# A change to a kernel

A Trainium2 kernel in raw Bass. Each change is traced through the code before it is run; then its result is given, and at the end why.

## The inputs

The reference program's inputs, by name, type and shape:

~~~text
x: float32 [6250, 256]
src: int32 [100000]
dst: int32 [100000]
edge_attr_3: float32 [100000, 3]
L0_gnn_W: float32 [256, 256]
L0_gnn_a_src: float32 [8, 32]
L0_gnn_a_dst: float32 [8, 32]
L0_gnn_edge_W: float32 [256, 3]
L0_gnn_edge_b: float32 [256]
L0_gnn_bias: float32 [256]
L0_mix_w_norm1: float32 [256]
L0_mix_w_qkv: float32 [256, 768]
L0_mix_w_out: float32 [256, 256]
L0_mix_b_out: float32 [256]
L0_mix_w_norm2: float32 [256]
L0_ffn_Wg: float32 [8, 256]
L0_ffn_bg: float32 [8]
L0_ffn_W1: float32 [8, 1024, 256]
L0_ffn_b1: float32 [8, 1024]
L0_ffn_W2: float32 [8, 256, 1024]
L0_ffn_b2: float32 [8, 256]
~~~

## The kernel

This version passes the check below. Parts that the changes do not touch are left out, as marked.

~~~python
from contextlib import ExitStack
import numpy as np
import concourse.bass as bass
from concourse import mybir
ALU = mybir.AluOpType
ACT = mybir.ActivationFunctionType
AX = mybir.AxisListType
F32 = mybir.dt.float32
BF16 = mybir.dt.bfloat16
I32 = mybir.dt.int32
P = 128
D = 256
KC = D // P
HEADS = 8
HD = D // HEADS
N = 6250
NT = 50
NP = NT * P
LAST = N // P
LAST_ROWS = N - LAST * P
HC = D + 2 * HEADS
HW = HD + 1
HX = HEADS * HW
# ... lines 24 to 26 left out
ET = 784
NS = 440
SG = 4
QUAD = 4
TILES = 2 * QUAD
# ... lines 32 to 39 left out
SUM_BANKS = 8
# ... lines 41 to 47 left out
RANGES = P // HEADS
# ... lines 49 to 53 left out
SLOTS = max(2 * NS, AHEAD + ET)
SRC_ROWS = 112
# ... lines 56 to 58 left out
class Pieces:
    def __init__(self, home):
        self.home, self.at = home, 0
    def take(self, words, dtype=F32):
        lo, self.at = self.at, self.at + words
        assert self.at <= self.home.shape[1]
        part = self.home[:, lo:self.at]
        return part if dtype is F32 else part.bitcast(dtype)
# ... lines 67 to 76 left out
            def _(pool):
                for s in used:
                    pool.sem_clear(s)
    ctx.callback(clear)
def semaphores(nc, ctx):
    made = []
    def sem(name):
        made.append(ctx.enter_context(nc.semaphore(name)))
        return made[-1]
    clear_after(nc, ctx, made)
    return sem
# ... lines 88 to 92 left out
        block = ctx.enter_context(nc.Block())
        @block.gpsimd
        def _(pool):
            step = Steps()
            nc.gpsimd.memset(c.ident[:], 0.0).then_inc(pool_step, 1)
            pool.wait_ge(pool_step, step.last())
            nc.gpsimd.affine_select(out=c.ident[:], in_=c.ident[:], compare_op=ALU.not_equal, fill=1.0,
                                    base=0, pattern=[[-1, P]], channel_multiplier=1).then_inc(pool_step, 1)
            pool.wait_ge(pool_step, step.last())
            nc.gpsimd.memset(c.ones[:], 1.0)
            nc.gpsimd.memset(c.zeros[:], 0.0)
            nc.gpsimd.memset(c.no_node[:], 0.0).then_inc(pool_step, 1)
            pool.wait_ge(pool_step, step.last())
            nc.gpsimd.iota(c.no_node[:, XW - 1:XW], [[0, 1]], base=N, channel_multiplier=1,
                           allow_small_or_imprecise_dtypes=True)
            nc.gpsimd.memset(c.minus_half[:], -0.5)
            nc.gpsimd.iota(c.lane[:], [[0, 1]], base=0, channel_multiplier=1, allow_small_or_imprecise_dtypes=True)
            nc.gpsimd.iota(c.lane16[:], [[1, P]], base=0, channel_multiplier=0,
                           allow_small_or_imprecise_dtypes=True)
# ... lines 112 to 117 left out
def pipeline(eng, n, stages, unroll=2, straight=0):
# ... lines 119 to 145 left out
    done(V.scalar_tensor_tensor(out=var[:], in0=var[:], scalar=1.0 / D, in1=half[:], op0=ALU.mult, op1=ALU.add))
def front(nc, c, io, wall, ms, r1, x_all, hrows, htab, xTtab, xntab, wparts, src, dst_i, attr, first_node, steps,
          block_row, tile_row, dst_in, attr_in, spare, dl, keys):
    with ExitStack() as ctx:
        sb = lambda name, shape, dt=F32: ctx.enter_context(nc.sbuf_tensor(name, shape, dt))
        sem = semaphores(nc, ctx)
        R = 4
# ... lines 153 to 165 left out
        middle, part, count = (small.take(NT) for _ in range(3))
        ci, lo, hi, steps_i = (small.take(NT, I32) for _ in range(4))
# ... lines 168 to 183 left out
        tiles_ready, blocks_ready, stored = sem("tiles_ready"), sem("blocks_ready"), sem("stored")
# ... lines 185 to 187 left out
        hrow_ready, rows_ready = sem("hrow_ready"), sem("rows_ready")
        xn_out, xT_out, h_out = ([sem(f"{n}_out{s}") for s in range(R)] for n in ("xn", "xT", "h"))
        chunk = lambda n: slice(n * CT, (n + 1) * CT)
        block = ctx.enter_context(nc.Block())
# ... lines 192 to 280 left out
            def done(ins):
                ins.then_inc(plan_step, 1)
                dve.wait_ge(plan_step, step.last())
# ... lines 284 to 410 left out
        def _(pe):
# ... lines 412 to 428 left out
            def project(t, s, i):
                pe.wait_ge(xT_ready, t + 1)
                if again(t, R):
                    pe.wait_ge(hrow_ready, t - R + 1)
                    pe.wait_ge(rows_ready, t - R + 1)
# ... lines 434 to 437 left out
            def sum_counts(t, s, i):
                if t == PLAN_AT:
                    pe.wait_ge(counted, COUNTED + 1)
                    nc.tensor.matmul(c.ps[1][:, 0:NT], c.ones[:], part, start=True, stop=True).then_inc(summed, 1)
            pipeline(pe, NT, [(2, project), (0, transpose_x), (0, sum_counts)], R, straight=NT)
            pe.wait_ge(src_ready, 1)
            for j in range(SRC_COLS):
                lo = j % 4 * SRC_ROWS
# ... lines 446 to 449 left out
        def _(act):
            act.wait_ge(blocks_cast, 1)
            act.wait_ge(middle_ready, 1)
            def count_sign(b):
# ... lines 454 to 456 left out
                nc.scalar.activation(signs[:, b % 2, :], all_blocks, ACT.Sign, bias=middle[:, b:b + 1], scale=-1.0,
                                     accum_out=part[:, b:b + 1]).then_inc(signed, 1)
# ... lines 459 to 476 left out
def gather_rows(nc, g, slot, htab, src, msg, gathered):
    for k in range(TILES):
        t = g * TILES + k
        nc.gpsimd.indirect_dma_start(msg[:, slot, k, :], None, htab,
                                     bass.IndirectOffsetOnAxis(ap=src[:, t:t + 1], axis=0)).then_inc(gathered, 16)
def keep_rows(nc, act, g, first, mtab, msg, alpha, rows_in, rows_out, collected):
    s, n = (g - first) % RING, (g - first) // RING
    act.wait_ge(rows_in[s], 16 * TILES * (n + 1))
    act.dma_start(mtab[:, g * TILES:(g + 1) * TILES, :], msg[:, s, :, :]).then_inc(rows_out[s], 16)
    nc.scalar.copy(alpha[:, (AHEAD + g * TILES) * HEADS:(AHEAD + (g + 1) * TILES) * HEADS].rearrange(
# ... lines 487 to 493 stand in the diff
        rows_in = gather_semaphores(c, RING)
        rows_out = [sem(f"early_out{s}") for s in range(RING)]
        collected = sem("early_collected")
        R = 4
        xT, qk = sb("xT2", [P, R, D]), sb("qk", [P, R, 2 * D])
        neg, pos = sb("neg", [P, 2, 2 * D]), sb("pos", [P, 2, 2 * D])
# ... lines 500 to 502 left out
            sem("proj2_made"), sem("neg_ready"), sem("v_ready"), sem("exp_ready"), sem("qk_ready"))
# ... lines 504 to 529 stand in the diff
                if again(t, R):
                    sp.wait_ge(proj_made, t - R + 1)
                sp.dma_start(xT[:, s, :], xTtab[bass.ds(t * P, P), :]).then_inc(xT_in[s], 16)
            def store(t, s, i):
                sp.wait_ge(qk_ready, t + 1)
                sp.dma_start(qtab[bass.ds(t * P, P), :], qk[:, s, 0:D]).then_inc(q_out[s], 16)
            def store_split(t, s, i):
                if t % 8 != 7 or t // 8 >= SG:
                    return
                g = t // 8
                sp.wait_ge(split_ready, g + 1)
# ... lines 541 to 560 stand in the diff
        def _(pool):
            for q in range(EARLY):
                if q >= RING:
                    pool.wait_ge(rows_out[q % RING], 16 * (q // RING))
                    pool.wait_ge(collected, q - RING + 1)
                gather_rows(nc, q, q % RING, htab, src, msg, rows_in[q % RING])
        @block.vector
        def _(dve):
            V, step = nc.vector, Steps()
            def done(ins):
                ins.then_inc(plan_step, 1)
                dve.wait_ge(plan_step, step.last())
            V.memset(v[:, :, :, P:P + 1], 1.0).then_inc(one_ready, 1)
            def negative_part(t, s, i):
# ... lines 575 to 579 left out
                V.tensor_scalar(neg[:, s % 2, :], qk_ps[s % 2][:], 0.0, None, ALU.min).then_inc(neg_ready, 1)
            def feature_map(t, s, i):
                dve.wait_ge(exp_ready, t + 1)
                if again(t, R):
                    if not (isinstance(t, int) and t - R >= LAST):
                        dve.wait_ge(kv_used, t - R + 1)
                    dve.wait_ge(q_out[s], 16 * i)
                V.tensor_tensor(qk[:, s, :], pos[:, s % 2, :], neg[:, s % 2, :], ALU.add).then_inc(qk_ready, 1)
            def split_attr(t, s, i):
# ... lines 589 to 594 left out
                cut = lambda n: split[:, g % 2, n, :, e * P:(e + 1) * P]
                left = attr_rest.rearrange("p (c e) -> p c e", c=4)
                a = attr[:, j, :].rearrange("p (c e) -> p c e", c=4)
                done(V.tensor_copy(cut(0), a))
                done(V.tensor_tensor(left, a, cut(0), ALU.subtract))
                done(V.tensor_copy(cut(1), left))
# ... lines 601 to 626 stand in the diff
                pe.wait_ge(xT_in[s], 16 * (i + 1))
                if again(t, 2):
                    pe.wait_ge(exp_ready, t - 1)
                for out, lo, n in ((v_ps[s % 2], COL_V, D), (qk_ps[s % 2][:, :], COL_QK, 2 * D)):
                    for k in range(KC):
                        last = nc.tensor.matmul(out, xT[:, s, k * P:(k + 1) * P], wall[:, k, lo:lo + n],
                                                start=(k == 0), stop=(k == KC - 1))
                last.then_inc(proj_made, 1)
            def sum_kv(t, s, i):
                first, last = (t == 0, t == LAST) if isinstance(t, int) else (False, False)
                rows = LAST_ROWS if last else P
                pe.wait_ge(qk_ready, t + 1)
                pe.wait_ge(v_ready, t + 1)
                if isinstance(t, int) and t > LAST:
                    return
                for m in range(KC):
                    made = nc.tensor.matmul(kv_ps[:, m, :], qk[0:rows, s, D + m * P:D + (m + 1) * P], v[0:rows, s, m, :],
# ... lines 644 to 655 stand in the diff
                act.wait_ge(proj_made, t + 1)
                if again(t, R):
                    act.wait_ge(kv_used, t - R + 1)
# ... lines 659 to 667 left out
            def keep(t, s, i):
                for q in range(EARLY):
                    if t == min(NT - 1, 3 * q + 5):
                        keep_rows(nc, act, q, 0, mtab, msg, alpha, rows_in, rows_out, collected)
# ... lines 672 to 725 stand in the diff
                                                         skip_runtime_bounds_check_because=PLANNED)
    return blocks
def load_tiles(nc, eng, tile_row, q):
    _, tiles = nc.values_load_multi_w_load_instructions(tile_row[0:1, bass.ds(q * QUAD, QUAD)], engines=[eng],
# ... lines 730 to 734 left out
def spread_turns():
    turns = []
    for q in range(NQ):
        turn = max(q + 1, keep_turn(min(q, NG - 1)))
        while turns.count(turn) >= 2:
            turn += 1
# ... lines 741 to 778 stand in the diff
        sem = semaphores(nc, ctx)
        R = RING
        att = sb("att_cols", [P, R, QUAD * 2 * P], BF16)
# ... lines 782 to 797 left out
        key_before = sb("key_before", [P, SG])
        keys_in, cut_step, cut_stored, cut_in = sem("keys_in"), sem("cut_step"), sem("cut_stored"), sem("cut_in")
        b_full = sb("b_full", [P, D])
# ... lines 801 to 806 stand in the diff
        att_zero = sem("att_cols_zero")
        h_out = [sem(f"h2_out{s}") for s in range(2)]
# ... lines 809 to 811 left out
        block = ctx.enter_context(nc.Block())
# ... lines 813 to 821 left out
        def _(sp):
            sp.wait_ge(b_zero, 1)
            sp.dma_start(b_full[0:1, :], b_out.rearrange("(o d) -> o d", o=1)).then_inc(b_in, 16)
            def load(q, s, i):
                if again(q, R):
                    sp.wait_ge(enc_made, QUAD * (q - R + 1))
# ... lines 828 to 834 left out
            def load_q(t, s, i):
                if again(t, 2):
                    sp.wait_ge(qz_ready, t - 1)
                sp.dma_start(q2[:, s, :], qtab[bass.ds(t * P, P), :]).then_inc(q_in[s], 16)
            def load_xn(t, s, i):
                if again(t, 2):
                    sp.wait_ge(h_ready, t - 1)
                sp.dma_start(xn2[:, s, :], xntab[bass.ds(t * P, P), :]).then_inc(xn_in[s], 16)
# ... lines 843 to 848 stand in the diff
            sp.wait_ge(att_zero, 1)
            pipeline(sp, NQ, [(-2, load), (-2, mix_tile(load_q), NM), (1, mix_tile(load_xn), NM),
# ... lines 851 to 854 left out
        def _(pool):
            for g in range(EARLY, NG):
                n = g - EARLY
                if n >= R:
                    pool.wait_ge(rows_out[n % R], 16 * (n // R))
                    pool.wait_ge(collected, n - R + 1)
                gather_rows(nc, g, n % R, htab, src, msg, rows_in[n % R])
        @block.tensor
        def _(pe):
# ... lines 864 to 891 left out
            def transpose_q(t, s, i):
                pe.wait_ge(qz_ready, t + 1)
                if again(t, 1):
                    pe.wait_ge(qT_ready, t)
                for k in range(KC):
# ... lines 897 to 902 stand in the diff
                for m in range(KC):
                    for k in range(KC):
                        nc.tensor.matmul(att_ps[:, m, :], qT[:, s, k * P:(k + 1) * P], mix[:, k, m * P:(m + 1) * P],
                                         start=(k == 0), stop=False)
                    last = nc.tensor.matmul(att_ps[:, m, :], c.ones[:], b_full[:, m * P:(m + 1) * P],
# ... lines 908 to 912 left out
        def _(act):
# ... lines 914 to 918 left out
            def matches(q):
                act.wait_ge(away_ready, q + 1)
                if q >= 2:
                    act.wait_ge(hdst_made, QUAD * (q - 1))
                nc.scalar.activation(onehotT[:, q % 2, :, :].rearrange("p k e -> p (k e)"), away[:], ACT.Relu,
                                     bias=c.ones[:, 0:1], scale=-1.0).then_inc(onehotT_ready, 1)
# ... lines 925 to 941 left out
            def squares(t, s, i):
# ... lines 943 to 945 left out
                nc.scalar.activation(squared[:], h[:, s, :], ACT.Square,
                                     accum_out=ss[:, bass.ds(t, 1)]).then_inc(ss_ready, 1)
            def keep(T, s, i):
# ... lines 949 to 951 left out
            def spread_s_src(T, s, i):
                for q in range(NQ):
                    if turns[q] == T:
# ... lines 955 to 960 left out
                        for k in range(QUAD):
                            nc.scalar.copy(s_src[:, q % SPREAD, 2 * k:2 * k + 2, :].rearrange("p e h -> p (e h)"),
                                           alpha[:, bass.ds((tiles[k] + AHEAD) * HEADS, 2 * HEADS)]).then_inc(spread, 1)
            def fetch_cuts(q, s, i):
# ... lines 965 to 968 left out
                if q == 44:
                    act.wait_ge(cut_stored, 16)
                    for h in range(HEADS):
                        rows = cut[h * RANGES:(h + 1) * RANGES, :]
# ... lines 973 to 987 left out
        def _(dve):
# ... lines 989 to 1010 left out
            def close(T, s, i):
                for q in range(NQ):
                    if turns[q] + 2 == T:
                        dve.wait_ge(red_ready, QUAD * (q + 1))
                        dve.wait_ge(spread, QUAD * (q + 1))
                        r = red[:, q % SPREAD, :, :]
                        mine = alpha[:, q * TILES * HEADS:(q + 1) * TILES * HEADS].rearrange("p (k h) -> p k h", k=TILES)
                        V.tensor_tensor(r, r, s_src[:, q % SPREAD, :, :], ALU.add).then_inc(sum_step, 1)
                        dve.wait_ge(sum_step, q + 1)
# ... lines 1020 to 1025 stand in the diff
                V.tensor_reduce(den[:], heads(qprod[:]), AX.X, ALU.add).then_inc(q_step, 1)
                dve.wait_ge(q_step, 4 * t + 2)
# ... lines 1028 to 1033 left out
                V.tensor_tensor(heads(qz[:, s, :]), heads(q2[:, s, :]),
                                z[:].unsqueeze(2).broadcast_to([P, HEADS, HD]), ALU.mult).then_inc(qz_ready, 1)
# ... lines 1036 to 1042 left out
            def find_cuts(q, s, i):
# ... lines 1044 to 1051 left out
                V.tensor_scalar(cut_rows, cut_rows, -FAR, None, ALU.mult).then_inc(cut_step, 1)
            pipeline(dve, NQ, [(0, mix_tile(normalise_q), NM), (3, mix_tile(add_residual), NM),
                               (0, close, turns[-1] + 3), (1, score), (0, find_cuts)], R, straight=NQ)
def softmax_numerators(nc, c, cut, cuts_within, alpha, a, most, ss, mtab, tile_row, msg, rows_in):
    with ExitStack() as ctx:
        sb = lambda name, shape, dt=F32: ctx.enter_context(nc.sbuf_tensor(name, shape, dt))
        sem = semaphores(nc, ctx)
# ... lines 1059 to 1061 left out
        ordered, turned, copied, step_sem = (
# ... lines 1063 to 1067 left out
        block = ctx.enter_context(nc.Block())
# ... lines 1069 to 1072 left out
        def _(sp):
            for q in range(RING):
                load_rows(nc, sp, q, q, mtab, tile_row, msg, rows_in)
        @block.gpsimd
        def _(pool):
            nc.gpsimd.tensor_scalar(ss[:], ss[:], 1.0 / D, RMS_EPS, ALU.mult, ALU.add).then_inc(ms_ready, 1)
            pool.wait_ge(ms_ready, 1)
            nc.gpsimd.tensor_tensor(ss[:], ss[:], c.minus_half[:].broadcast_to([P, NN]), ALU.pow)
        @block.tensor
        def _(pe):
# ... lines 1083 to 1094 left out
            for d in range(2):
                pe.wait_ge(ends_ready, d + 1)
                lo = d * P
# ... lines 1098 to 1111 left out
        def _(act):
            def order(n):
                g0, w = groups[n]
                nc.scalar.copy(top[:, g0 * P:(g0 + w) * P].rearrange("p (t h g) -> p t h g", t=w, g=RANGES),
                               by_range[:, g0:g0 + w]).then_inc(ordered, 1)
            order(0)
            order(1)
            for n, (g0, w) in enumerate(groups):
                if n + 2 < len(groups):
                    order(n + 2)
                act.wait_ge(turned, n + 1)
                nc.scalar.copy(a[:, g0 * P:(g0 + w) * P], c.ps[n % 4][:, 0:w * P]).then_inc(copied, 1)
            for n, (g0, w) in enumerate(groups):
                act.wait_ge(back, n + 1)
                nc.scalar.activation(by_range[:, g0:g0 + w],
                                     c.ps[n % 4][:, 0:w * P].rearrange("p (t h g) -> p t h g", t=w, g=RANGES),
                                     ACT.Exp, scale=-1.0).then_inc(exp_ready, 1)
        @block.vector
        def _(dve):
            V, step = nc.vector, Steps()
            def done(ins):
                ins.then_inc(step_sem, 1)
                dve.wait_ge(step_sem, step.last())
# ... lines 1135 to 1137 left out
            for n, (g0, w) in enumerate(groups):
                lo, hi = g0 * P, (g0 + w) * P
# ... lines 1140 to 1165 left out
def load_rows(nc, sp, q, s, mtab, tile_row, msg, rows_in, made=None):
# ... lines 1167 to 1173 left out
        sb = lambda name, shape, dt=F32: ctx.enter_context(nc.sbuf_tensor(name, shape, dt))
        sem = semaphores(nc, ctx)
        R = RING
# ... lines 1177 to 1179 left out
        plan = sb("bank_plan_used", [1, 4, NS + 1], I32)
# ... lines 1181 to 1191 left out
        block = ctx.enter_context(nc.Block())
        bank = lambda b: c.banks[:, bass.ds(b, 1), 0:HX].rearrange("p o n -> p (o n)")
        NM = 2 * NN
        @block.sync
        def _(sp):
            sp.dma_start(plan[:], bank_plan).then_inc(plan_in, 16)
            for j, row in enumerate((bias, w_norm2)):
                sp.dma_start(rows_sb[:, j, :], row.rearrange("(o d) -> o d", o=1).broadcast_to([P, D])
                             ).then_inc(setup_in, 16)
            def load(q, s, i):
                if again(q, R):
                    load_rows(nc, sp, q, s, mtab, tile_row, msg, rows_in, (sums_made, QUAD * (q - R + 1)))
            def load_hx(t, s, i):
                if again(t, 2):
                    sp.wait_ge(y_ready, t - 1)
                for buf, table in ((h, ytab), (x2, x)):
                    sp.dma_start(buf[:, s, :], table[bass.ds(t * P, P), :]).then_inc(hx_in[s], 16)
            def store(t, s, i):
                sp.wait_ge(y_ready, t + 1)
                sp.dma_start(ytab[bass.ds(t * P, P), :], y[:, s, :]).then_inc(y_out[s], 16)
            pipeline(sp, NQ, [(0, load), (0, mix_tile(load_hx), NM), (4, mix_tile(store), NM)], R)
            for s in range(2):
                sp.wait_ge(y_out[s], 16 * len(range(s, NN, 2)))
        half = acc.shape[1] // 2
        @block.gpsimd
        def _(pool):
            nc.gpsimd.memset(acc[:, half:, 0:HX], 0.0).then_inc(zeroed, 1)
            pool.wait_ge(setup_in, 32)
            def add_bias(t, s, i):
                pool.wait_ge(hx_in[s], 32 * (i + 1))
                nc.gpsimd.tensor_tensor(x2[:, s, :], x2[:, s, :], rows_sb[:, 0, :], ALU.add).then_inc(x2_ready, 1)
            pipeline(pool, NN, [(0, add_bias)])
# ... lines 1224 to 1318 left out
MT = (TOPK * N + EXPERTS * (P - 1)) // P
# ... lines 1320 to 1331 left out
        sb = lambda name, shape, dt=F32: ctx.enter_context(nc.sbuf_tensor(name, shape, dt))
        sem = semaphores(nc, ctx)
# ... lines 1334 to 1368 left out
        turned, nT_ready, gate_made = sem("nT_made"), sem("nT_ready"), sem("gate_made")
# ... lines 1370 to 1374 left out
        block = ctx.enter_context(nc.Block())
# ... lines 1376 to 1527 left out
            def done(ins):
                ins.then_inc(step_sem, 1)
                dve.wait_ge(step_sem, step.last())
# ... lines 1531 to 1643 left out
def run_experts(nc, c, xs, out, space, w1, w1_in, w2, w2_in, b1t, b2, expert_row, row_of_tile):
    with ExitStack() as ctx:
        sb = lambda name, shape, dt=F32: ctx.enter_context(nc.sbuf_tensor(name, shape, dt))
        sem = semaphores(nc, ctx)
        R = 4
# ... lines 1649 to 1662 left out
        block = ctx.enter_context(nc.Block())
# ... lines 1664 to 1667 left out
        def _(sp):
            sp.dma_start(bias1[:], b1t).then_inc(bias_in, 16)
            sp.dma_start(bias2.rearrange("p e d -> p (e d)"),
                         b2.rearrange("e d -> (e d)").rearrange("(o n) -> o n", o=1).broadcast_to([P, EXPERTS * D])
                         ).then_inc(bias_in, 16)
            def load(t, s, i):
                row = sp.value_load(row_of_tile[0:1, bass.ds(t, 1)], min_val=0, max_val=NO_TILE)
                if again(t, R):
                    sp.wait_ge(y_ready, t - R + 1)
                sp.dma_start(x[:, s, :], xs[bass.ds(row, P), :]).then_inc(x_in[s], 16)
            pipeline(sp, MT, [(0, load)], R)
        @block.gpsimd
        def _(pool):
            def add_rows(t, s, i):
                if again(t, 1):
                    pool.wait_ge(added, 16 * t)
                wait_apart(pool, y_ready, t + 1, c.passed)
                nc.gpsimd.indirect_dma_start(
                    out, bass.IndirectOffsetOnAxis(ap=node[:, s:s + 1], axis=0), y[:, s, :], None,
                    compute_op=ALU.add).then_inc(added, 16)
            pipeline(pool, MT, [(0, add_rows)], R)
            pool.wait_ge(added, 16 * MT)
        @block.tensor
        def _(pe):
# ... lines 1692 to 1702 left out
            def hidden(t, s, i):
                e = expert(t)
                pe.wait_ge(xT_ready, t + 1)
                for n in range(2):
                    lo = n * 512
# ... lines 1708 to 1714 left out
            def turn_h(t, s, i):
                for n in range(2):
# ... lines 1717 to 1719 left out
                    for k in range(4):
                        lo = (4 * n + k) * P
# ... lines 1722 to 1736 left out
        def _(act):
            def copy_xT(t, s, i):
                act.wait_ge(xT_made, t + 1)
                if again(t, 2):
                    act.wait_ge(h_made, 2 * (t - 1))
                nc.scalar.copy(xT[:, s % 2, :], xT_ps[s % 2]).then_inc(xT_ready, 1)
            def copy_h(t, s, i):
                for n in range(2):
                    act.wait_ge(h_made, 2 * t + n + 1)
                    if again(t, 1):
                        act.wait_ge(hT_made, 2 * t - 1 + n)
                    nc.scalar.copy(h[:, n * 512:(n + 1) * 512], h_ps[n][:]).then_inc(h_ready, 1)
            pipeline(act, MT, [(0, copy_xT), (1, copy_h)], R)
# ... lines 1750 to 1780 left out
def build(nc, io):
    with ExitStack() as ctx:
        sb = lambda name, shape, dt=F32: ctx.enter_context(nc.sbuf_tensor(name, shape, dt))
        dram = lambda name, shape, dt=F32: nc.dram_tensor(name, shape, dt, kind="Internal").ap()
        c = Shared()
        c.banks = ctx.enter_context(nc.psum_tensor("banks", [P, 8, 512], F32))
        c.ps = [c.banks[:, b, :] for b in range(8)]
        c.ident = sb("ident", [P, P])
        c.ones = sb("ones", [P, P])
        c.zeros, c.lane = sb("zeros", [P, D]), sb("lane", [P, 1])
        c.no_node = sb("no_node", [P, XW])
        c.minus_half = sb("minus_half", [P, 1])
        c.gathered = [ctx.enter_context(nc.semaphore(f"gathered{s}")) for s in range(20)]
        c.passed = ctx.enter_context(nc.semaphore("passed"))
        c.lane16 = sb("lane16", [P, P], BF16)
        htab, mtab = dram("htab", [NP, HX]), dram("mtab", [P, ET, HX])
        qtab, xntab = dram("qtab", [NP, D]), dram("xntab", [NP, D])
        xTtab = dram("xTtab", [NP, D])
        ytab = dram("ytab", [NP, D])
# ... lines 1800 to 1804 left out
        hrows = pieces.take(low_words)[:, 0:NT * HX].rearrange("p (t n) -> p t n", t=NT)
        dl = pieces.take(2 * NS).rearrange("p (n e) -> p n e", e=2)
        src = pieces.take(ET, I32)
        alpha = pieces.take(SLOTS * HEADS)
        cut_words = pieces.take(RL // 2 + 1)
        cut = cut_words.bitcast(BF16)
        key_rows = pieces.take(SG * 2 * P).rearrange("p (g n) -> p g n", g=SG)
        cut_rows = pieces.take(SG * P, BF16).rearrange("p (g n) -> p g n", g=SG)
        s_src = pieces.take(SPREAD * TILES * HEADS).rearrange("p (q k h) -> p q k h", q=SPREAD, k=TILES)
        block_row, tile_row = (pieces.take(SG * P, I32)[0:1] for _ in range(2))
        acc = big[:, 0:acc_words].rearrange("p (t n) -> p t n", t=NT)[:, :, 0:XW]
        w1 = big[:, acc_words:acc_words + w1_words].rearrange("p (e c n) -> p e c n", e=EXPERTS, c=KC)
# ... lines 1817 to 1822 stand in the diff
        with ExitStack() as edge_ctx:
            sb = lambda name, shape, dt=F32: edge_ctx.enter_context(nc.sbuf_tensor(name, shape, dt))
            wparts = sb("wparts", [P, D], BF16)
            with ExitStack() as dense_ctx:
                db = lambda name, shape, dt=F32: dense_ctx.enter_context(nc.sbuf_tensor(name, shape, dt))
                wall, ms, r1 = db("wall", [P, KC, WALL]), db("ms", [P, NT]), db("r1", [P, NT])
                dst_i, attr = db("dst_i", [P, 2 * SG, P], I32), db("attr", [P, 2 * SG, 4 * P])
                first_node = db("first_node", [P, SG])
                dst_in, attr_in = gather_semaphores(c, 2)
                with nc.sbuf_tensor("x_all", [P, NT, D], F32) as x_all:
                    front(nc, c, io, wall, ms, r1, x_all, hrows, htab, xTtab, xntab, wparts, src, dst_i, attr,
# ... lines 1834 to 1848 stand in the diff
            sum_messages(nc, c, mtab, tile_row, msg, rows_in, dl, bank_plan, alpha, acc, io["x"], io["gnn_bias"], io["w_norm2"], ss, ytab)
        with (nc.sbuf_tensor("w2", [P, EXPERTS, HIC, D], F32) as w2, nc.semaphore("w1_in") as w1_in,
              nc.semaphore("w2_in") as w2_in, nc.sbuf_tensor("expert_row", [1, MT], I32) as expert_row,
              nc.sbuf_tensor("row_of_tile", [1, MT], I32) as row_of_tile):
            finish_and_route(nc, c, acc, ytab, io["out"], io["gate_w"], io["gate_b"], io["w1t"], w1, w1_in,
# ... lines 1854 to 1885 left out
def kernel(**inputs):
# ... lines 1887 to 1890 left out
    io = {n[3:]: nc.dram_tensor(n, a.shape, mybir.dt.from_np(a.dtype), kind="ExternalInput").ap()
          for n, a in arrays.items()}
    io["out"] = nc.dram_tensor("out", [NP, D], F32, kind="ExternalOutput").ap()
# ... lines 1894 to 1896 left out
~~~

## The check

Each version is built for the chip and then run in the instruction-level simulator with its race detector on. The run must end, and the outputs must be finite and agree with the reference within bounds. A version can fail by a data race, a semaphore race, a deadlock, NaN or inf, wrong values, a read of memory that it has not written, or a refusal by the build. The simulator fills memory that was never written with NaN and refuses most reads of bytes that still belong to an earlier tile. The race detector takes semaphore waits and drains, with what follows from them, as order. Queue order serves between TensorE's matmuls and transposes, except in the row-tile case below; on another engine it does not order a compute instruction's write after an earlier compute instruction's read, whatever the distance. It also counts as data races, when nothing orders them, two engines on one PSUM bank and 32-partition quadrant, reads included; two matmuls from different row tiles of one tiling mode into one bank and quadrant; and two Pool instructions in which different Q7 cores both read or both write the same 16 partitions, the cores being counted from each operand's start partition. A wait on an engine's compute instruction covers its earlier compute instructions. Most reads of SBUF or PSUM bytes last written under another tensor's name are refused, padding included.

## Change 1, to the kernel above

~~~diff
--- before.py
+++ after.py
@@ -487,7 +487,7 @@
                        "p (k h) -> p k h", k=TILES),
                    msg[:, s, :, :].rearrange("p k (h d) -> p k h d", h=HEADS)[:, :, :, HD]).then_inc(collected, 1)
 def project_dense(nc, c, r1, wall, xTtab, qtab, htab, mtab, src, alpha, spare, msg, dst_i, attr, first_node, dl,
-                  attr_parts, dlrows, keytab, block_row, bank_plan):
+                  attr_parts, dlrows, keytab, block_row, bank_plan, w_out, mixtab):
     with ExitStack() as ctx:
         sb = lambda name, shape, dt=F32: ctx.enter_context(nc.sbuf_tensor(name, shape, dt))
         sem = semaphores(nc, ctx)
@@ -504,26 +504,37 @@
         scale_ready, kv_used, one_ready = sem("scale_ready"), sem("kv_used"), sem("one_ready")
         xT_in = [sem(f"xT_in{s}") for s in range(R)]
         q_out = [sem(f"q_out{s}") for s in range(R)]
-        dst_f = neg[:].rearrange("p a (b n) -> p (a b) n", n=P)
         own = dst_i[:].bitcast(F32)
         key_rows = lambda g: keytab[1 + g * P * 2 * P:1 + (g + 1) * P * 2 * P].rearrange("(p n) -> p n", p=P)
         after = sb("after", [P, SG])
         later = Pieces(alpha[:, (AHEAD + EARLY * TILES) * HEADS:])
         attr_rest = later.take(4 * P)
-        dst16 = attr_rest.bitcast(BF16).rearrange("p (g n) -> p g n", g=SG)
         split = later.take(2 * 3 * 4 * P, BF16).rearrange("p (a b c n) -> p a b c n", a=2, b=3, c=4)
         used = Pieces(attr[:].rearrange("p a n -> p (a n)"))
-        bank_rows = used.take(6 * (NS + 1))[0:1].rearrange("p (j n) -> p j n", j=6)
-        ranks = used.take(NS + 1, I32)[0:1]
-        plan = Pieces(spare).take(4 * (NS + 1), I32)[0:1]
+        dst_f, work = used.take(2 * SG * P).rearrange("p (b n) -> p b n", n=P), used.take(2 * SG * P)
+        dst16 = used.take(4 * P).bitcast(BF16).rearrange("p (g n) -> p g n", g=SG)
+        wo = used.take(KC * D).rearrange("p (c n) -> p c n", c=KC)
+        kv, kvT, diag = (used.take(KC * P).rearrange("p (c n) -> p c n", c=KC) for _ in range(3))
+        mixed = pos[:].rearrange("p a b -> p (a b)")[:, 0:KC * D + D]
+        sums = sb("k_sums", [P, KC])
+        free = Pieces(spare)
+        plan = free.take(4 * (NS + 1), I32)[0:1]
+        bank_rows = [home.take(NS + 1)[0:1] for home in (free, free, free, later, later, later)]
+        ranks = sb("bank_ranks", [1, NS + 1], I32)[:]
         plan = plan.rearrange("p (j n) -> p j n", j=4)
         plan_step, plan_ready, stored = sem("plan2_step"), sem("plan_ready"), sem("plan_stored")
         split_ready, split_out = sem("split_ready"), [sem(f"split_out{s}") for s in range(2)]
         rows_ready, fields_ready, turned = sem("dl_rows_ready"), sem("fields_ready"), sem("fields_turned")
+        wo_in, kv_zero, kv_ready, kv_turned, kvT_ready, mix_made = (
+            sem("wo_in"), sem("kv_zero"), sem("kv_ready"), sem("kv_turned"), sem("kvT_ready"), sem("mix_made"))
+        sums_ready, diag_ready, mixed_ready = sem("k_sums_ready"), sem("diag_ready"), sem("mixed_ready")
         block = ctx.enter_context(nc.Block())
         v_ps = [c.ps[b][:, 0:D] for b in (0, 1)]
         qk_ps = [c.ps[2], c.ps[3]]
         kv_ps = c.ps[4][:, 0:KC * (P + 1)].rearrange("p (c n) -> p c n", c=KC)
+        kvT_ps = c.ps[7][:, 0:D].rearrange("p (c n) -> p c n", c=KC)
+        ksum_ps = c.ps[1][:, 0:D].rearrange("p (c n) -> p c n", c=KC)
+        mix_ps = c.ps[0][:, :].rearrange("p (c n) -> p c n", c=KC)
         @block.sync
         def _(sp):
             def load(t, s, i):
@@ -541,20 +552,30 @@
                 for j in range(3):
                     sp.dma_start(attr_parts[j * 4:j * 4 + 4, g * P:(g + 1) * P, :].rearrange("c p e -> p c e"),
                                  split[:, g % 2, j, :, :]).then_inc(split_out[g % 2], 16)
-            pipeline(sp, NT, [(0, load), (3, store), (4, store_split)], R, straight=NT)
-            sp.wait_ge(rows_ready, 1)
-            for g in range(SG):
-                sp.dma_start(dlrows.rearrange("q (k n) -> (q k) n", k=QUAD)[g * P:(g + 1) * P, :], dst16[:, g, :]
-                             ).then_inc(stored, 16)
-            sp.wait_ge(fields_ready, 1)
-            sp.dma_start(keytab[0:1].rearrange("(o n) -> o n", o=1), c.minus_half[0:1, :]).then_inc(stored, 16)
-            for g in range(SG):
-                sp.dma_start(key_rows(g), own[:, 2 * g:2 * g + 2, :].rearrange("p e n -> p (e n)")).then_inc(stored, 16)
-            sp.wait_ge(plan_ready, 1)
-            sp.dma_start(bank_plan, plan).then_inc(stored, 16)
+            def store_fields(t, s, i):
+                if t == FIELDS_AT:
+                    sp.wait_ge(split_ready, SG)
+                    sp.dma_start(wo, w_out.rearrange("(c p) n -> p c n", p=P)).then_inc(wo_in, 16)
+                if t == FIELDS_AT + 4:
+                    sp.wait_ge(rows_ready, 1)
+                    for g in range(SG):
+                        sp.dma_start(dlrows.rearrange("q (k n) -> (q k) n", k=QUAD)[g * P:(g + 1) * P, :], dst16[:, g, :]
+                                     ).then_inc(stored, 16)
+                if t == FIELDS_AT + 8:
+                    sp.wait_ge(fields_ready, 1)
+                    sp.dma_start(keytab[0:1].rearrange("(o n) -> o n", o=1), c.minus_half[0:1, :]).then_inc(stored, 16)
+                    for g in range(SG):
+                        sp.dma_start(key_rows(g), own[:, 2 * g:2 * g + 2, :].rearrange("p e n -> p (e n)")
+                                     ).then_inc(stored, 16)
+                if t == FIELDS_AT + 10:
+                    sp.wait_ge(plan_ready, 1)
+                    sp.dma_start(bank_plan, plan).then_inc(stored, 16)
+            pipeline(sp, NT, [(0, load), (3, store), (4, store_split), (0, store_fields)], R, straight=NT)
+            sp.wait_ge(mixed_ready, 1)
+            sp.dma_start(mixtab, mixed).then_inc(stored, 16)
             for s in range(R):
                 sp.wait_ge(q_out[s], 16 * len(range(s, NT, R)))
-            sp.wait_ge(stored, 16 * (2 * SG + 2))
+            sp.wait_ge(stored, 16 * (2 * SG + 3))
             for s in range(2):
                 sp.wait_ge(split_out[s], 16 * 3 * SG // 2)
         @block.gpsimd
@@ -601,26 +622,56 @@
                 done(V.tensor_tensor(cut(2), left, cut(1), ALU.subtract))
                 if e == 1:
                     dve.sem_inc(split_ready, 1)
-            pipeline(dve, NT, [(1, feature_map), (0, negative_part), (0, split_attr)], R, straight=NT)
             group = lambda ap: ap.rearrange("p (g e) n -> p g (e n)", g=SG)
             wide = lambda ap: ap.unsqueeze(2).broadcast_to([P, SG, 2 * P])
+            wide_work = work.rearrange("p (g n) -> p g n", g=SG)
+            def edge_fields(t, s, i):
+                if t == FIELDS_AT:
+                    done(V.tensor_copy(dst_f, dst_i[:]))
+                    done(V.tensor_scalar(after[:], first_node[:], 1.0, None, ALU.add))
+                if t == FIELDS_AT + 1:
+                    done(V.tensor_tensor(group(dst_f), group(dst_f), wide(first_node[:]), ALU.subtract))
+                if t == FIELDS_AT + 2:
+                    V.tensor_copy(dst16, group(dst_f)).then_inc(rows_ready, 1)
+                if t == FIELDS_AT + 3:
+                    done(V.tensor_scalar(own, dst_f, 0.0, None, ALU.is_ge))
+                if t == FIELDS_AT + 4:
+                    done(V.scalar_tensor_tensor(out=own, in0=dst_f, scalar=float(P), in1=own, op0=ALU.is_lt, op1=ALU.mult))
+                if t == FIELDS_AT + 5:
+                    done(V.tensor_tensor(wide_work, group(dst_f), wide(after[:]), ALU.add))
+                if t == FIELDS_AT + 6:
+                    V.tensor_tensor(group(own), wide_work, group(own), ALU.mult).then_inc(fields_ready, 1)
+                if t == FIELDS_AT + 7:
+                    V.memset(kv, 0.0).then_inc(kv_zero, 1)
+                if FIELDS_AT + 8 <= t < FIELDS_AT + 8 + SG:
+                    if t == FIELDS_AT + 8:
+                        dve.wait_ge(turned, 1)
+                    g = t - FIELDS_AT - 8
+                    n = min(P, NS - g * P)
+                    bank = c.ps[5 + g // 2][:, (g % 2) * 2 * P:(g % 2 + 1) * 2 * P]
+                    V.tensor_copy(dl[:, g * P:g * P + n, :], bank.rearrange("p (e n) -> p n e", e=2)[:, 0:n, :])
+            def bank_steps(t, s, i):
+                if t % 4 == 0 and t // 4 - 1 in range(PLAN_PARTS):
+                    plan_banks(V, done, block_row, bank_rows, ranks, plan, t // 4 - 1)
+                    if t // 4 == PLAN_PARTS:
+                        dve.sem_inc(plan_ready, 1)
+            pipeline(dve, NT, [(1, feature_map), (0, negative_part), (0, split_attr), (0, edge_fields), (0, bank_steps)],
+                     R, straight=NT)
+            dve.wait_ge(kv_used, LAST + 1)
+            dve.wait_ge(kv_zero, 1)
+            V.tensor_copy(sums[:], kv_ps[:, :, P]).then_inc(sums_ready, 1)
+            for hd in range(HEADS):
+                rows = slice(HD * hd % P, HD * hd % P + HD)
+                V.tensor_copy(kv[rows, HD * hd // P, rows], kv_ps[rows, HD * hd // P, rows]).then_inc(kv_ready, 1)
+            dve.wait_ge(sums_ready, 1)
+            for m in range(KC):
+                V.tensor_scalar(diag[:, m, :], c.ident[:], sums[:, m:m + 1], None, ALU.mult).then_inc(diag_ready, 1)
+            dve.wait_ge(kv_turned, 1)
+            V.tensor_copy(kvT, kvT_ps).then_inc(kvT_ready, 1)
             dve.wait_ge(qk_ready, NT)
-            done(V.tensor_copy(dst_f, dst_i[:]))
-            V.tensor_scalar(after[:], first_node[:], 1.0, None, ALU.add)
-            done(V.tensor_tensor(group(dst_f), group(dst_f), wide(first_node[:]), ALU.subtract))
-            V.tensor_copy(dst16, group(dst_f)).then_inc(rows_ready, 1)
-            done(V.tensor_scalar(own, dst_f, 0.0, None, ALU.is_ge))
-            done(V.scalar_tensor_tensor(out=own, in0=dst_f[:], scalar=float(P), in1=own, op0=ALU.is_lt, op1=ALU.mult))
-            work = pos[:].rearrange("p a b -> p (a b)").rearrange("p (g n) -> p g n", g=SG)
-            done(V.tensor_tensor(work, group(dst_f), wide(after[:]), ALU.add))
-            V.tensor_tensor(group(own), work, group(own), ALU.mult).then_inc(fields_ready, 1)
-            plan_banks(V, done, block_row, bank_rows, ranks, plan)
-            dve.sem_inc(plan_ready, 1)
-            dve.wait_ge(turned, 1)
-            for g in range(SG):
-                n = min(P, NS - g * P)
-                bank = c.ps[g // 2][:, (g % 2) * 2 * P:(g % 2 + 1) * 2 * P]
-                V.tensor_copy(dl[:, g * P:g * P + n, :], bank.rearrange("p (e n) -> p n e", e=2)[:, 0:n, :])
+            dve.wait_ge(mix_made, 1)
+            V.tensor_copy(mixed[:, KC * D:].rearrange("p (c n) -> p c n", c=KC), ksum_ps)
+            V.tensor_copy(mixed[:, 0:KC * D].rearrange("p (c n) -> p c n", c=KC), mix_ps).then_inc(mixed_ready, 1)
         @block.tensor
         def _(pe):
             def project(t, s, i):
@@ -644,12 +695,26 @@
                                             start=(first and m == 0), stop=last, skip_group_check=True)
                 made.then_inc(kv_used, 1)
             pe.wait_ge(one_ready, 1)
-            pipeline(pe, NT, [(0, project), (2, sum_kv)], R)
+            def turn_fields(t, s, i):
+                if t == FIELDS_AT + 5:
+                    pe.wait_ge(rows_ready, 1)
+                    for n in range(2 * SG):
+                        last = nc.tensor.transpose(c.ps[5 + n // 4][:, (n % 4) * P:(n % 4 + 1) * P], dst_f[:, n, :], c.ident[:])
+                    last.then_inc(turned, 1)
+            pipeline(pe, NT, [(0, project), (2, sum_kv), (0, turn_fields)], R, straight=NT)
+            pe.wait_ge(kv_ready, HEADS)
+            for m in range(KC):
+                last = nc.tensor.transpose(kvT_ps[:, m, :], kv[:, m, :], c.ident[:])
+            last.then_inc(kv_turned, 1)
             pe.wait_ge(exp_ready, NT)
-            pe.wait_ge(rows_ready, 1)
-            for n in range(2 * SG):
-                last = nc.tensor.transpose(c.ps[n // 4][:, (n % 4) * P:(n % 4 + 1) * P], dst_f[:, n, :], c.ident[:])
-            last.then_inc(turned, 1)
+            pe.wait_ge(diag_ready, KC)
+            for m in range(KC):
+                nc.tensor.matmul(ksum_ps[:, m, :], c.ones[:], diag[:, m, :], start=True, stop=True)
+            pe.wait_ge(kvT_ready, 1)
+            pe.wait_ge(wo_in, 16)
+            for m in range(KC):
+                last = nc.tensor.matmul(mix_ps[:, m, :], kvT[:, m, :], wo[:, m, :], start=True, stop=True)
+            last.then_inc(mix_made, 1)
         @block.scalar
         def _(act):
             def evacuate(t, s, i):
@@ -672,54 +737,6 @@
             pipeline(act, NT, [(0, evacuate), (0, keep)], R, straight=NT)
             for s in range(RING):
                 act.wait_ge(rows_out[s], 16 * len(range(s, EARLY, RING)))
-def mix_weights(nc, c, w_out, mix, ksum):
-    with ExitStack() as ctx:
-        sb = lambda name, shape, dt=F32: ctx.enter_context(nc.sbuf_tensor(name, shape, dt))
-        sem = semaphores(nc, ctx)
-        wo, kv, kvT, diag = sb("wo", [P, KC, D]), sb("kv", [P, KC, P]), sb("kvT", [P, KC, P]), sb("diag", [P, KC, P])
-        sums = sb("k_sums", [P, KC])
-        wo_in, kv_zero, kv_ready, kv_turned, kvT_ready, mix_made = (
-            sem("wo_in"), sem("kv_zero"), sem("kv_ready"), sem("kv_turned"), sem("kvT_ready"), sem("mix_made"))
-        sums_ready, diag_ready = sem("k_sums_ready"), sem("diag_ready")
-        block = ctx.enter_context(nc.Block())
-        kv_ps = c.ps[4][:, 0:KC * (P + 1)].rearrange("p (c n) -> p c n", c=KC)
-        kvT_ps = c.ps[1][:, 0:D].rearrange("p (c n) -> p c n", c=KC)
-        mix_ps = c.ps[0][:, :].rearrange("p (c n) -> p c n", c=KC)
-        ksum_ps = c.ps[2][:, 0:D].rearrange("p (c n) -> p c n", c=KC)
-        @block.sync
-        def _(sp):
-            sp.dma_start(wo[:], w_out.rearrange("(c p) n -> p c n", p=P)).then_inc(wo_in, 16)
-        @block.vector
-        def _(dve):
-            nc.vector.memset(kv[:], 0.0).then_inc(kv_zero, 1)
-            nc.vector.tensor_copy(sums[:], kv_ps[:, :, P]).then_inc(sums_ready, 1)
-            dve.wait_ge(kv_zero, 1)
-            for hd in range(HEADS):
-                rows = slice(HD * hd % P, HD * hd % P + HD)
-                nc.vector.tensor_copy(kv[rows, HD * hd // P, rows], kv_ps[rows, HD * hd // P, rows]).then_inc(kv_ready, 1)
-            dve.wait_ge(sums_ready, 1)
-            for m in range(KC):
-                nc.vector.tensor_scalar(diag[:, m, :], c.ident[:], sums[:, m:m + 1], None, ALU.mult
-                                        ).then_inc(diag_ready, 1)
-            dve.wait_ge(kv_turned, 1)
-            nc.vector.tensor_copy(kvT[:], kvT_ps).then_inc(kvT_ready, 1)
-            dve.wait_ge(mix_made, 1)
-            nc.vector.tensor_copy(ksum[:].rearrange("p (c n) -> p c n", c=KC), ksum_ps)
-            nc.vector.tensor_copy(mix[:], mix_ps)
-        @block.tensor
-        def _(pe):
-            pe.wait_ge(kv_ready, HEADS)
-            for m in range(KC):
-                last = nc.tensor.transpose(kvT_ps[:, m, :], kv[:, m, :], c.ident[:])
-            last.then_inc(kv_turned, 1)
-            pe.wait_ge(diag_ready, KC)
-            for m in range(KC):
-                nc.tensor.matmul(ksum_ps[:, m, :], c.ones[:], diag[:, m, :], start=True, stop=True)
-            pe.wait_ge(kvT_ready, 1)
-            pe.wait_ge(wo_in, 16)
-            for m in range(KC):
-                last = nc.tensor.matmul(mix_ps[:, m, :], kvT[:, m, :], wo[:, m, :], start=True, stop=True)
-            last.then_inc(mix_made, 1)
 def load_blocks(nc, eng, block_row, q):
     _, blocks = nc.values_load_multi_w_load_instructions(block_row[0:1, bass.ds(q * QUAD, QUAD)], engines=[eng],
                                                          min_val=0, max_val=NT - 1,
@@ -741,38 +758,49 @@
         turns.append(turn)
     assert turns == sorted(turns) and max(t - q for q, t in enumerate(turns)) <= SPREAD - 2
     return turns
-def plan_banks(V, done, block_row, rows, ranks, plan):
-    block, new, keep, before, rank, home = (rows[0:1, n, :] for n in range(6))
+def plan_banks(V, done, block_row, rows, ranks, plan, part):
+    block, new, keep, before, rank, home = rows
     n = NS + 1
-    done(V.memset(block[:, NS:n], -1.0))
-    done(V.tensor_copy(block[:, 0:NS], block_row[0:1, 0:NS]))
-    V.memset(new[:, 0:1], 0.0)
-    V.memset(before[:, 0:1], 0.0)
-    done(V.memset(home, 0.0))
-    done(V.tensor_tensor(new[:, 1:n], block[:, 1:n], block[:, 0:NS], ALU.not_equal))
-    V.tensor_scalar(keep, new, -1.0, 1.0, ALU.mult, ALU.add)
-    done(V.tensor_tensor(before[:, 1:n], new[:, 1:n], block[:, 0:NS], ALU.mult))
-    V.tensor_tensor_scan(rank, new, home, 0.0, ALU.add, ALU.add)
-    done(V.tensor_tensor_scan(block, keep, before, float(NT - 1), ALU.mult, ALU.add))
-    V.tensor_copy(plan[0:1, 3, :], block)
-    for shift, out in ((0, plan[0:1, 0, :]), (1, plan[0:1, 1, :]), (SUM_BANKS - 1, plan[0:1, 2, :])):
-        done(V.tensor_scalar(home, rank, float(shift), None, ALU.add))
-        done(V.tensor_copy(ranks, home))
-        done(V.tensor_single_scalar(ranks, ranks, 3, ALU.arith_shift_right))
-        done(V.tensor_copy(keep, ranks))
-        done(V.scalar_tensor_tensor(out=out, in0=keep, scalar=-float(SUM_BANKS), in1=home, op0=ALU.mult, op1=ALU.add))
+    if part == 0:
+        done(V.memset(block[:, NS:n], -1.0))
+        done(V.tensor_copy(block[:, 0:NS], block_row[0:1, 0:NS]))
+        V.memset(new[:, 0:1], 0.0)
+        V.memset(before[:, 0:1], 0.0)
+        done(V.memset(home, 0.0))
+    if part == 1:
+        done(V.tensor_tensor(new[:, 1:n], block[:, 1:n], block[:, 0:NS], ALU.not_equal))
+        done(V.tensor_scalar(keep, new, -1.0, 1.0, ALU.mult, ALU.add))
+    if part == 2:
+        done(V.tensor_tensor(before[:, 1:n], new[:, 1:n], block[:, 0:NS], ALU.mult))
+    if part == 3:
+        done(V.tensor_tensor_scan(rank, new, home, 0.0, ALU.add, ALU.add))
+    if part == 4:
+        done(V.tensor_tensor_scan(block, keep, before, float(NT - 1), ALU.mult, ALU.add))
+        V.tensor_copy(plan[0:1, 3, :], block)
+    if part >= 5:
+        j = (part - 5) // 2
+        shift, out = ((0, plan[0:1, 0, :]), (1, plan[0:1, 1, :]), (SUM_BANKS - 1, plan[0:1, 2, :]))[j]
+        if part % 2 == 1:
+            done(V.tensor_scalar(home, rank, float(shift), None, ALU.add))
+            done(V.tensor_copy(ranks, home))
+        else:
+            done(V.tensor_single_scalar(ranks, ranks, 3, ALU.arith_shift_right))
+            done(V.tensor_copy(keep, ranks))
+            done(V.scalar_tensor_tensor(out=out, in0=keep, scalar=-float(SUM_BANKS), in1=home, op0=ALU.mult, op1=ALU.add))
 def load_plan(nc, eng, plan, j, q, most):
     _, values = nc.values_load_multi_w_load_instructions(plan[0:1, j, bass.ds(q * QUAD, QUAD)], engines=[eng],
                                                          min_val=0, max_val=most,
                                                          skip_runtime_bounds_check_because=PLANNED)
     return values
 SPREAD = 11
+FIELDS_AT = 33
+PLAN_PARTS = 11
 def mix_tile(fn):
     def run(q, s, i):
         if s % 2 == 0:
             fn(2 * i + s // 2, s // 2, i)
     return run
-def score_edges_and_mix(nc, c, wparts, hrows, htab, mtab, attr_parts, dlrows, src, block_row, tile_row, alpha, s_src, msg, mix,
+def score_edges_and_mix(nc, c, wparts, hrows, htab, mtab, attr_parts, dlrows, src, block_row, tile_row, alpha, s_src, msg, mixtab, mix,
                         ksum, b_out, qtab, xntab, ytab, ss, keytab, key_rows, cuttab, cut_rows, cut, cuts_within):
     with ExitStack() as ctx:
         sb = lambda name, shape, dt=F32: ctx.enter_context(nc.sbuf_tensor(name, shape, dt))
@@ -801,6 +829,7 @@
         q2, xn2 = sb("q2", [P, 2, D]), sb("xn2", [P, 2, D])
         qprod, qz, qT = sb("qprod", [P, D]), sb("qz", [P, 2, D]), sb("qT", [P, 2, D])
         den, z = sb("den", [P, HEADS]), sb("z", [P, HEADS])
+        mix_in = sem("mix_in")
         h, squared = sb("h2", [P, 2, D]), sb("h2_squared", [P, D], BF16)
         b_zero, b_in = sem("b_zero"), sem("b_in")
         q_in, xn_in = ([sem(f"{n}_in{s}") for s in range(2)] for n in ("q2", "xn2"))
@@ -843,6 +872,8 @@
             def store_h(t, s, i):
                 sp.wait_ge(h_ready, t + 1)
                 sp.dma_start(ytab[bass.ds(t * P, P), :], h[:, s, :]).then_inc(h_out[s], 16)
+            for out, lo in ((mix[:].rearrange("p c n -> p (c n)"), 0), (ksum[:], KC * D)):
+                sp.dma_start(out, mixtab[:, lo:lo + (KC * D if lo == 0 else D)]).then_inc(mix_in, 16)
             sp.dma_start(key_rows, keytab[1:1 + KEYS].rearrange("(g p n) -> p g n", p=P, n=2 * P)).then_inc(keys_in, 16)
             sp.dma_start(key_before[:], keytab[0:KEYS].rearrange("(g p n) -> p g n", p=P, n=2 * P)[:, :, 0],
                          allow_slow_non_contiguous=True).then_inc(keys_in, 16)
@@ -897,6 +928,8 @@
                     last = nc.tensor.transpose(qT_ps[:, k, :], qz[:, s, k * P:(k + 1) * P], c.ident[:])
                 last.then_inc(qT_made, 1)
             def attend(t, s, i):
+                if isinstance(t, int) and t == 0:
+                    pe.wait_ge(mix_in, 32)
                 pe.wait_ge(qT_ready, t + 1)
                 if again(t, 1):
                     pe.wait_ge(h_ready, t)
@@ -1020,6 +1053,8 @@
                         V.scalar_tensor_tensor(out=mine, in0=r, scalar=0.2, in1=r, op0=ALU.mult, op1=ALU.max
                                                ).then_inc(alpha_ready, 1)
             def normalise_q(t, s, i):
+                if isinstance(t, int) and t == 0:
+                    dve.wait_ge(mix_in, 32)
                 dve.wait_ge(q_in[s], 16 * (i + 1))
                 V.tensor_tensor(qprod[:], q2[:, s, :], ksum[:], ALU.mult).then_inc(q_step, 1)
                 dve.wait_ge(q_step, 4 * t + 1)
@@ -1817,6 +1852,7 @@
         keytab, cuttab = dram("keytab", [KEYS + 1]), dram("cuttab", [KEYS], BF16)
         steps = dram("steps", [2, SG * P], I32)
         bank_plan = dram("bank_plan", [1, 4, NS + 1], I32)
+        mixtab = dram("mixtab", [P, KC * D + D])
         attr_parts = dram("attr_parts", [12, SG * P, 2 * P], BF16)
         dlrows = dram("dlrows", [SG * P // QUAD, TILES * P], BF16)
         xs = dram("xs", [NO_TILE + P, XW])
@@ -1834,15 +1870,14 @@
                           first_node, steps, block_row, tile_row, dst_in, attr_in, alpha, dl, cut_words)
                 with nc.sbuf_tensor("msg0", [P, RING, TILES, HX], F32) as msg:
                     project_dense(nc, c, r1, wall, xTtab, qtab, htab, mtab, src, alpha, cut_words, msg, dst_i, attr, first_node,
-                                  dl, attr_parts, dlrows, keytab, block_row, bank_plan)
+                                  dl, attr_parts, dlrows, keytab, block_row, bank_plan, io["w_out"], mixtab)
             ss, cuts_within = sb("ss", [P, NN]), sb("cuts_within", [P, 1])
             with ExitStack() as gather_ctx:
                 gb = lambda name, shape: gather_ctx.enter_context(nc.sbuf_tensor(name, shape, F32))
                 msg = gb("msg", [P, RING, TILES, HX])
                 mix, ksum = gb("mix", [P, KC, D]), gb("ksum", [P, D])
-                mix_weights(nc, c, io["w_out"], mix, ksum)
                 score_edges_and_mix(nc, c, wparts, hrows, htab, mtab, attr_parts, dlrows, src, block_row, tile_row, alpha, s_src, msg,
-                                    mix, ksum, io["b_out"], qtab, xntab, ytab, ss, keytab, key_rows, cuttab, cut_rows, cut, cuts_within)
+                                    mixtab, mix, ksum, io["b_out"], qtab, xntab, ytab, ss, keytab, key_rows, cuttab, cut_rows, cut, cuts_within)
             msg, rows_in = sb("msg2", [P, RING, TILES, HX]), gather_semaphores(c, RING)
             softmax_numerators(nc, c, cut, cuts_within, alpha[:, 0:2 * NS * HEADS], big[:, 0:RL], big[:, RL:2 * RL], ss,
                                mtab, tile_row, msg, rows_in)
~~~

### Trace

1. The hunks, in order.
- `project_dense` gains `w_out` and `mixtab`.
- The setup moves `dst_f`, `work`, `dst16`, `wo`, `kv`, `kvT` and `diag` into `attr`, `mixed` into `pos`, and `bank_rows` into `spare` and `alpha`. `sums` and `ranks` are new tensors, nine semaphores are added, and the PSUM views use banks 0, 1 and 7.
- The sync block moves the tail stores into `store_fields` at trips 33, 37, 41 and 43, and adds a `mixtab` store.
- The vector block moves the tail into `edge_fields` (trips 33 to 44) and `bank_steps` (every fourth trip), then the mix work.
- The tensor block adds `turn_fields` at trip 38 into banks 5 and 6, then the mix matmuls.
- `mix_weights` is removed, and `plan_banks` is cut into parts 0 to 10.
- `score_edges_and_mix` loads `mix` and `ksum` from `mixtab` under `mix_in`.
- `build` declares `mixtab` and passes it.

2. Space in `attr`. It holds 2*SG*4*P = 8*512 = 4096 words per partition. The takes are 1024 + 1024 + 512 + 512 + 3*256 = 3840, so the `Pieces` assertion holds. The `spare` views take 7*441 = 3087 words. RL is left out, so that assertion is not formed here. `mixed` needs 2*256 + 256 = 768 of the 1024 words in `pos`.

3. Is `attr` overwritten while `split_attr` still reads it? On the vector engine each copy and subtract goes through `done`, which waits for completion. The DMA of `wo` follows `sp.wait_ge(split_ready, SG)`, and the increment `dve.sem_inc(split_ready, 1)` follows the last `done` of a group. `dst_f` is first written at trip 33 by the same engine. `split_attr` trips are mostly left out, but `store_split` at `t // 8 < SG` ends at t = 31, which matches. Closed on the printed lines.

4. `edge_fields` by hand. Trip 33 writes `dst_f` and `after`, each through `done`. Trip 34 subtracts in place through `done`. Trip 35 writes `dst16` and raises `rows_ready`. Trips 36 and 37 write `own` over `dst_i`, whose last read is trip 33's completed copy. Trip 38 writes `wide_work`, trip 39 raises `fields_ready`, and trip 40 zeroes `kv`. Trips 41 to 44 copy banks 5 and 6 to `dl` after `turned`. TensorE reads `dst_f` at its trip 38 after `rows_ready`; nothing writes `dst_f` later. Its eight transposes fill bank 5 (n 0 to 3) and bank 6 (n 4 to 7), while the pipeline uses banks 0 to 4. Data order is sound.

5. Do the waits of SyncE line up with the vector trips that raise them?
- SP trip 37 waits for `rows_ready`, raised at vector trip 35.
- SP trip 41 waits for `fields_ready`, raised at vector trip 39.
- SP trip 43 (`FIELDS_AT + 10`) waits for `plan_ready`.

The raise is in `bank_steps`: `if t % 4 == 0 and t // 4 - 1 in range(PLAN_PARTS)`, then `if t // 4 == PLAN_PARTS: dve.sem_inc(plan_ready, 1)`. With PLAN_PARTS = 11, part 0 runs at t = 4, part 5 at t = 24 and part 10 at t = 44. The increment comes at t = 44. The first two waits look back two trips; the third looks one trip forward.

6. Can the vector engine reach the end of trip 44 while SP stands in trip 43? SP's list is `[(0, load), (3, store), (4, store_split), (0, store_fields)]`. The body of `pipeline` is left out; its offsets are delays in trips, as `(3, store)` after `(0, load)` and the early `(-2, load)` elsewhere require. So SP issues `load(43)`, `store(40)`, `store_split(39)`, then `store_fields(43)`, and `load(44)` only after that wait passes.

Tile 44 has s = 0 and i = 11. PE's `pe.wait_ge(xT_in[s], 16 * (i + 1))` wants 192. The loads of slot 0 issued by then are t = 0, 4, ..., 40, eleven of them, giving 176. So `project(44)` does not start and `proj_made` stays at 44.

7. Does the vector engine need `project(44)` before `bank_steps(44)`? Its list runs `feature_map(43)`, `negative_part(44)`, `split_attr(44)`, `edge_fields(44)`, `bank_steps(44)`. `negative_part(44)` reads `qk_ps[s % 2]`, the output of `project(44)`. Its wait stands in the left-out lines 575 to 579, but a read of that PSUM tile needs TensorE's completion, and the passing version needs that order to be free of a race. A wait for `proj_made` at 45 is therefore implied. The cycle is then: SP waits for `plan_ready`, the vector engine waits for `proj_made` 45, PE waits for `xT_in[0]` 192, and SP must issue `load(44)` to meet it.

8. Could another issuer break the cycle? The only `xT` loads are `load` on SP, and the only `plan_ready` increment is in `bank_steps`. The Bass queue of SP is in order, so the later DMA is not issued past a failing wait. `straight=NT` makes t a Python integer in every trip, so `t == 43` and `t == 44` are both met exactly. Nothing breaks it.

9. The remaining places, briefly.
- `plan_banks`: the undone memsets of part 0 are covered by the later `done` on the same engine. Each later part starts from completed operands, and the `plan[0:1, 3, :]` copy precedes later waits.
- Mix work: `kv_ps` is read after `kv_used` reaches LAST + 1 = 49, and `sum_kv(49)` returns early. `kv_zero` precedes the `kv` copies. `ksum_ps` in bank 1 and `mix_ps` in bank 0 are written after `exp_ready` reaches NT; ScalarE's reads of `v_ps` are in left-out lines, and the final `v_ready` order is not visible.
- `mixed` reuses `pos`: `dve.wait_ge(qk_ready, NT)` covers the last reads of it, and `exp_ready` ordered ScalarE's writes.
- `stored` counts 4 + 1 + 4 + 1 + 1 = 11 DMAs, equal to 2*SG + 3.
- `mix_in` reaches 32 from two DMAs, and both readers wait for 32 at t = 0. The `mixtab` store is waited for before its block ends.

10. Weighing. The data movement closes on its own semaphores where printed. The finding is that SP waits at trip 43 for a signal given at vector trip 44, while the load for tile 44 sits behind that wait. This does not depend on timing, so it is met on every schedule, before any of the mix code. The unseen links are the body of `pipeline` and the wait in `negative_part`, which its PSUM read requires. The forecast is a hang around tile 44 of the dense projection.

Verdict before the run: it deadlocks (chance of passing: 5 in 100).

### Result

The version deadlocked.

~~~text
DeadlockException: Deadlock detected!
simulate(): machine quiescent with 10 timeline(s) still parked — deadlock:
  Core 0: PE waits for SP, SP waits for DVE, DVE waits for PE.
  The program has branches, so an instruction said to be still to come may never run.
  Core 0: PE is stuck at I-3788 (EventSemaphore, just before kernel.py:683): xT_in0 (Sem184) is 176 and must be >= 192. SP I-2270 (DMACopy, kernel.py:543) would add 16, but comes 1 instruction after I-2268, where SP is stuck; 1 more instruction would add to it.
  Core 0: SP is stuck at I-2268 (DMACopy, kernel.py:572): plan_ready (Sem193) is 0 and must be >= 1. DVE I-3275 (EventSemaphore, just before kernel.py:608) would add 1, but comes 5 instructions after I-3267, where DVE is stuck.
  Core 0: DVE is stuck at I-3267 (TensorScalarPtr, kernel.py:601): proj2_made (Sem176) is 44 and must be >= 45. PE I-3792 (Matmult, kernel.py:683) would add 1, but comes 4 instructions after I-3788, where PE is stuck; 5 more instructions would add to it.
  Core 0: ACT is stuck at I-4253 (EventSemaphore, just before kernel.py:725): proj2_made (Sem176) is 44 and must be >= 45. PE I-3792 (Matmult, kernel.py:683) would add 
~~~

## Trying a fix

Steps 5 to 8 found this. SP's `plan_ready` at 0 is their trip 43 wait; PE's `xT_in0` at 176, needing 192, is the unissued `load(44)`; DVE's `proj2_made` at 44, needing 45, confirms `negative_part(44)`. The plan store belongs after `load(44)`.

~~~diff
--- before.py
+++ after.py
@@ -568,5 +568,5 @@
                         sp.dma_start(key_rows(g), own[:, 2 * g:2 * g + 2, :].rearrange("p e n -> p (e n)")
                                      ).then_inc(stored, 16)
-                if t == FIELDS_AT + 10:
+                if t == FIELDS_AT + 12:
                     sp.wait_ge(plan_ready, 1)
                     sp.dma_start(bank_plan, plan).then_inc(stored, 16)
~~~

At SP trip 45 the loads of tiles 44 and 45 precede the plan wait, so PE can project tile 44 and the vector engine can finish `bank_steps(44)`. `store(42)` needs only `feature_map(42)`, from vector trip 43. The other field waits look back at least two trips, and `stored` still counts 11. The new mix work after the pipeline has not yet run, so a fault there could still show, though its printed order closes. Chance of passing: 86 in 100.

The patched version passed the check.

The run confirms that moving the plan wait to SP trip 45 ends the cycle, and that the mix work after the pipeline completes; the patched version was not run on a chip. The patch cures the fault and keeps the whole change. It gives up only that the `bank_plan` store is issued two trips later. Trip 44 would also do by the printed order, since `load(44)` stands first in the trip; that was not run.

## Why change 1 failed

The deciding rule, shown by the message, is that a failing wait holds back every later instruction of its engine, loads included. Before the change `sp.wait_ge(plan_ready, 1)` stood after SP's pipeline, when every load had been issued, so the vector engine could always reach the signal. A chip would hang too (not run): the Trainium skill's page Debugging Trainium Hangs names an unsatisfiable set of semaphore waits as a cause.

The trace in hindsight. Steps 5 to 8 decided it, and they hold. Step 6 rested on the left-out body of `pipeline`, and step 7 on the left-out wait in `negative_part`; the message confirms both the wait and the place of the next load behind SP's wait. Step 9 left open the order of ScalarE's `v_ps` reads before the mix matmuls. The printed `pe.wait_ge(v_ready, t + 1)` stands before the early return of `sum_kv`, so PE has waited for 50 by then; that this covers the reads is likely, as the increment is in left-out lines. The failing run never got there, but the patched version keeps those lines and raised no race, which settles it for the simulator only. Two details are false: step 1 counts trip 33 among the moved stores, but SP loads `wo` there, and step 10 puts the hang before any of the mix code, although that load and the memset of `kv` at vector trip 40 come earlier; neither touches the cycle.

To carry over. When tail work is folded into a software pipeline, follow each new wait on a load-issuing queue back to its signal and to all that the signal needs, through the other engines too; if any of it is queued behind the wait, in the same trip or a later one, it deadlocks. A signal that comes in a later trip than the wait is the first place to look.
